# A change to a kernel

A Trainium2 kernel in raw Bass. Each change is traced through the code before it is run; then its result is given, and at the end why.

## The inputs

From the reference program:

~~~python
kernel_name = 'mk_xattn_ffn_d4_seqx_r8_e91ff7'
~~~

The reference program's inputs, by name, type and shape:

~~~text
x: float32 [128, 64, 128]
ctx_1024: float32 [128, 64, 128]
mask_Bx1xSxS2_if1: int32 [128, 1, 64, 64]
mask_Bx1x1xS2_bk0: bool [128, 1, 1, 64]
mask_Bx1xSxS2_ik1: int32 [128, 1, 64, 64]
mask_BxSxS2_ik1: int32 [128, 64, 64]
L0_xattn_W_q: float32 [128, 128]
L0_xattn_b_q: float32 [128]
L0_xattn_W_k: float32 [128, 128]
L0_xattn_b_k: float32 [128]
L0_xattn_W_v: float32 [128, 128]
L0_xattn_b_v: float32 [128]
L0_xattn_W_o: float32 [128, 128]
L0_xattn_b_o: float32 [128]
L0_ffn_gate_w: float32 [128, 8]
L0_ffn_gate_b: float32 [8]
L0_ffn_expert_w: float32 [8, 128, 128]
L0_ffn_expert_b: float32 [8, 128]
L1_xattn_Wq: float32 [128, 128]
L1_xattn_Wk: float32 [128, 128]
L1_xattn_Wv: float32 [128, 128]
L1_xattn_Wo: float32 [128, 128]
L1_xattn_rel_bias: float32 [16, 32]
L1_ffn_gate_w: float32 [2, 128]
L1_ffn_w1: float32 [2, 128, 512]
L1_ffn_b1: float32 [2, 512]
L1_ffn_w2: float32 [2, 512, 128]
L1_ffn_b2: float32 [2, 128]
L1_ffn_sw1: float32 [128, 512]
L1_ffn_sb1: float32 [512]
L1_ffn_sw2: float32 [512, 128]
L1_ffn_sb2: float32 [128]
L2_xattn_Wq: float32 [128, 128]
L2_xattn_bq: float32 [128]
L2_xattn_Wk: float32 [128, 128]
L2_xattn_bk: float32 [128]
L2_xattn_Wv: float32 [128, 128]
L2_xattn_bv: float32 [128]
L2_xattn_Wo: float32 [128, 128]
L2_xattn_bo: float32 [128]
L2_ffn_router_w: float32 [7, 128]
L2_ffn_routing_bias: float32 [7]
L2_ffn_sw1: float32 [352, 128]
L2_ffn_sw2: float32 [128, 352]
L2_ffn_sw3: float32 [352, 128]
L2_ffn_ew1: float32 [7, 352, 128]
L2_ffn_ew2: float32 [7, 128, 352]
L2_ffn_ew3: float32 [7, 352, 128]
L3_xattn_gamma: float32 [128]
L3_xattn_beta: float32 [128]
L3_ffn_Wq: float32 [4, 128, 128]
L3_ffn_bq: float32 [4, 128]
L3_ffn_Wk: float32 [4, 128, 128]
L3_ffn_bk: float32 [4, 128]
L3_ffn_Wv: float32 [4, 128, 128]
L3_ffn_bv: float32 [4, 128]
L3_ffn_Wg1: float32 [128, 128]
L3_ffn_bg1: float32 [128]
L3_ffn_Wg2: float32 [128, 4]
L3_ffn_bg2: float32 [4]
L3_ffn_Wo: float32 [128, 128]
L3_ffn_bo: float32 [128]
~~~

## The kernel

This version passes the check below. Parts that the changes do not touch are left out, as marked.

~~~python
from contextlib import ExitStack
import itertools
import math
import numpy as np
import concourse.bass as bass
from concourse import mybir
ALU = mybir.AluOpType
ACT = mybir.ActivationFunctionType
AX = mybir.AxisListType
F32 = mybir.dt.float32
F32R = mybir.dt.float32r
BF16 = mybir.dt.bfloat16
I32 = mybir.dt.int32
U8 = mybir.dt.uint8
P = 128
S = 64
B2 = 2
H = 16
DH = P // H
RING = 4
EPS = 1e-5
MASKED = -(2.0 ** 100)
def wait(eng, sem, n, last=None):
    if isinstance(n, int):
        if last is not None:
            n = min(n, last)
        if n <= 0:
            return
    eng.wait_ge(sem, n)
# ... lines 30 to 51 left out
    c.nc, c.NT = nc, NT
    c.sb = lambda name, shape, dt=F32: ctx.enter_context(nc.sbuf_tensor(name, shape, dt))
    c.x = c.sb("x_all", [P, NT, P])
    c.stats = c.sb("ln_stats", [P, NT, 6])
    c.rstd = c.sb("ln_rstd", [P, NT])
    c.nmr = c.sb("ln_neg_mean_rstd", [P, NT])
    c.ln_tmp = c.sb("ln_tmp", [P, 3, NT])
    c.ident = c.sb("ident", [P, P])
# ... lines 60 to 63 left out
        block = ctx.enter_context(c.nc.Block())
# ... lines 65 to 84 left out
def load_weights(c, parts, sems):
    with ExitStack() as ctx:
        block = ctx.enter_context(c.nc.Block())
        s_sp, s_act = sems("weights_sp"), sems("weights_act")
        half = (len(parts) + 1) // 2
        @block.sync
        def _(sp):
            for dst, src in parts[:half]:
                sp.dma_start(dst, src).then_inc(s_sp, 16)
            sp.wait_ge(s_sp, 16 * half)
        @block.scalar
        def _(act):
            for dst, src in parts[half:]:
                act.dma_start(dst, src).then_inc(s_act, 16)
            if parts[half:]:
                act.wait_ge(s_act, 16 * (len(parts) - half))
def load_x(c, x_dram, parts, sems, rel=None):
    NT = c.NT
    CH = 8
    with ExitStack() as ctx:
        block = ctx.enter_context(c.nc.Block())
        landed = [sems(f"x_landed{q}") for q in range(NT // CH)]
        stats_made, weights_landed = sems("x_stats_made"), sems("weights_landed")
        if rel:
            table = ctx.enter_context(c.nc.sbuf_tensor("rel_table", [H, 32], F32))
            line = ctx.enter_context(c.nc.sbuf_tensor("rel_line", [H, 2 * S], F32))
            bias = ctx.enter_context(c.nc.sbuf_tensor("rel_bias", [P, H, S], F32))
# ... lines 112 to 118 left out
        def _(sp):
            for q in range(NT // CH):
                sp.dma_start(c.x[:, q * CH:(q + 1) * CH, :],
                             x_dram[q * CH * P:(q + 1) * CH * P, :].rearrange("(t p) d -> p t d", p=P)
                             ).then_inc(landed[q], 16)
        @block.scalar
        def _(act):
            if rel:
                act.dma_start(table[:, :], rel["dram"]).then_inc(loaded, 16)
            for dst, src in parts:
                act.dma_start(dst, src).then_inc(weights_landed, 16)
            if parts:
                act.wait_ge(weights_landed, 16 * len(parts))
        @block.gpsimd
        def _(pool):
            if rel:
# ... lines 135 to 143 left out
                for b in range(B2):
                    pool.dma_start(bias[S * b:S * b + S, :, :],
# ... lines 146 to 148 left out
        def _(dve):
# ... lines 150 to 156 left out
            for q in range(NT // CH):
                dve.wait_ge(landed[q], 16)
                for t in range(q * CH, (q + 1) * CH):
                    dve.bn_stats(c.stats[:, t, :], c.x[:, t, :]).then_inc(stats_made, 1)
            if rel:
                dve.wait_ge(spread, 16 * B2)
                dve.tensor_copy(rel["parts"][0:S, :, :], bias[0:S, :, :]).then_inc(split, 1)
                dve.tensor_copy(high[S:P, :, :], bias[S:P, :, :]).then_inc(split, 1)
                dve.wait_ge(split, 2)
                dve.tensor_tensor(rel["parts"][S:P, :, :], bias[S:P, :, :], high[S:P, :, :], ALU.subtract
# ... lines 167 to 176 stand in the diff
        @block.vector
        def _(dve):
            dve.tensor_tensor(mean, mean_e, mean_o, ALU.add).then_inc(step, 1)
            dve.tensor_tensor(diff, mean_e, mean_o, ALU.subtract).then_inc(step, 1)
            dve.tensor_tensor(var, m2_e, m2_o, ALU.add).then_inc(step, 1)
            dve.wait_ge(step, 3)
            dve.scalar_tensor_tensor(out=diff, in0=diff, scalar=P / 4.0, in1=diff,
# ... lines 184 to 191 stand in the diff
            dve.scalar_tensor_tensor(out=c.nmr[:, :], in0=mean, scalar=-0.5, in1=c.rstd[:, :],
                                     op0=ALU.mult, op1=ALU.mult).then_inc(step, 1)
            dve.wait_ge(step, 7)
        @block.scalar
        def _(act):
            act.wait_ge(var_made, 1)
            act.activation(diff, var, ACT.Sqrt).then_inc(root_made, 1)
def attention(c, name, sems, w, mask=None, key_mask=False, rel=None, scale=1.0, ctxT=None, q_bias=None, k_bias=None,
              v_bias_col=None, out_bias=None, moe=None):
    nc, NT = c.nc, c.NT
    DEPTH = 8
    NE = 4 if moe else 1
    masked = mask is not None
    with ExitStack() as ctx:
        sb = lambda n, shape, dt=F32: ctx.enter_context(nc.sbuf_tensor(f"{name}_{n}", shape, dt))
        pb = lambda n, shape: ctx.enter_context(nc.psum_tensor(f"{name}_{n}", shape, F32))
        sem = lambda n: sems(f"{name}_{n}")
        xhat = sb("xhat", [P, RING, P])
        xT = sb("xT", [P, RING, NE, P])
        ctx_sb = None if moe else sb("ctxT", [P, RING, P])
# ... lines 212 to 216 left out
        less = sb("less_max", [P, 2, H, S])
        PT = sb("probs_T", [P, 2, 8, P])
# ... lines 219 to 222 left out
            M_raw = sb("mask_raw", [P, RING, S], U8 if key_mask else I32)
            Mb = sb("mask_bias", [P, RING, S], BF16)
# ... lines 225 to 228 left out
        psO = pb("O", [P, 512])
        ON, Y = 256, 256
        ctx_loaded = [] if moe else [sem(f"ctx_loaded{r}") for r in range(RING)]
        mask_loaded = [sem(f"mask_loaded{r}") for r in range(RING)] if masked else []
        xhat_made, xT_done, xT_kept = sem("xhat_made"), sem("xT_done"), sem("xT_kept")
# ... lines 234 to 237 left out
        o_done, rden_made, on_made = sem("o_done"), sem("rden_made"), sem("on_made")
        oT_done, oT_kept, y_done = sem("oT_done"), sem("oT_kept"), sem("y_done")
        x_based, x_summed, stats_made, zeroed = sem("x_based"), sem("x_summed"), sem("stats_made"), sem("zeroed")
        def at(i, r, lag):
            u = i - lag
            if not isinstance(u, int) or 0 <= u < NT:
                yield u, (r - lag) % RING
        def turns(u, s, n):
            return (u - s) * (n // RING) + n
        block = ctx.enter_context(nc.Block())
# ... lines 248 to 495 left out
    nc, NT = c.nc, c.NT
    DEPTH = 8
    FILL = 1e-9
    with ExitStack() as ctx:
        sb = lambda n, shape, dt=F32: ctx.enter_context(nc.sbuf_tensor(f"{name}_{n}", shape, dt))
        pb = lambda n, shape: ctx.enter_context(nc.psum_tensor(f"{name}_{n}", shape, F32))
        sem = lambda n: sems(f"{name}_{n}")
        xhat, xT = sb("xhat", [P, RING, P]), sb("xT", [P, RING, P])
        ctx_sb = sb("ctxT", [P, RING, P])
# ... lines 505 to 507 left out
        M_raw = sb("mask_raw", [P, RING, S], I32)
        W = sb("weights", [P, RING, H, S])
        X = sb("X", [P, 2, P])
        psS, psX = pb("S", [P, 4, 512]), pb("psX", [P, B2, 512])
        psTQK, psVY = pb("TQK", [P, 512]), pb("VY", [P, 512])
        Q, K, Y = P, 2 * P, P
        ctx_loaded = [sem(f"ctx_loaded{r}") for r in range(RING)]
        mask_loaded = [sem(f"mask_loaded{r}") for r in range(RING)]
        cleared, xhat_made, xT_done, xT_kept = sem("cleared"), sem("xhat_made"), sem("xT_done"), sem("xT_kept")
# ... lines 517 to 519 left out
        y_done, x_based, x_summed, stats_made = sem("y_done"), sem("x_based"), sem("x_summed"), sem("stats_made")
        def at(i, r, lag):
            u = i - lag
            if not isinstance(u, int) or 0 <= u < NT:
                yield u, (r - lag) % RING
        def turns(u, s):
            return (u - s) * 4 + 16
        block = ctx.enter_context(nc.Block())
        @block.sync
        def _(sp):
            def step(i, r):
                for u, s in at(i, r, 0):
                    wait(sp, qk_done, u - 3)
                    sp.dma_start(ctx_sb[:, s, :], ctxT[:, bass.ds(u * P, P)]).then_inc(ctx_loaded[s], 16)
                    wait(sp, w_made, u - 3)
                    sp.dma_start(M_raw[:, s, :], mask[bass.ds(u * P, P), :]).then_inc(mask_loaded[s], 16)
            run_steps(sp, NT, DEPTH, RING, step)
# ... lines 537 to 663 left out
def split_weights(c, name, parts, sems, whole=()):
# ... lines 665 to 671 left out
        block = ctx.enter_context(nc.Block())
        hi_made, lo_made = sems(name + "_hi"), sems(name + "_lo")
        @block.scalar
        def _(act):
            for t, (shape, _, hi, lo) in zip(staged, parts):
                act.activation(hi, t[tuple(slice(None) for _ in shape)], ACT.Copy).then_inc(hi_made, 1)
        @block.vector
        def _(dve):
            for i, (t, (shape, _, hi, lo)) in enumerate(zip(staged, parts)):
                dve.wait_ge(hi_made, i + 1)
                dve.tensor_tensor(lo, t[tuple(slice(None) for _ in shape)], hi, ALU.subtract).then_inc(lo_made, 1)
            dve.wait_ge(lo_made, len(parts))
# ... lines 684 to 687 left out
GT = 4
# ... lines 689 to 693 left out
        self.xhat = ctx.enter_context(nc.sbuf_tensor(name + "_xhat", [P, 2, GT, P], F32))
# ... lines 695 to 697 left out
        self.xhat_made, self.xT_done = sems(name + "_xhat_made"), sems(name + "_xT_done")
# ... lines 699 to 726 left out
    def at(i, r, lag):
        u = i - lag
        if not isinstance(u, int) or 0 <= u < NG:
            yield u, (r - lag) % 2
    return at
def gate_logits(c, name, sems, gate, bias, E, r=None):
    nc, NT, NG = c.nc, c.NT, c.NT // GT
# ... lines 734 to 741 left out
        block = ctx.enter_context(nc.Block())
        at = steps_of(NG)
        @block.scalar
        def _(act):
            def step(i, r_):
                for u, s in at(i, r_, 0):
                    if not r:
                        wait(act, turned, (u - 1) * GT)
                    for k in range(GT):
                        t = u * GT + k
                        out = r.xhat[:, t, :] if r else xhat[:, s, k, :]
                        act.activation(out, c.x[:, t, :], ACT.Identity, bias=c.nmr[:, bass.ds(t, 1)],
                                       scale=c.rstd[:, bass.ds(t, 1)]).then_inc(normed, 1)
            run_steps(act, NG, 4, 2, step)
# ... lines 756 to 778 left out
            def step(i, r_):
                for u, s in at(i, r_, 1):
                    wait(dve, turned, (u + 1) * GT)
                    wait(dve, l_done, (u - 1) * GT)
                    dve.tensor_copy(xT[:, s, :], psT[:, s, :]).then_inc(kept, 1)
# ... lines 784 to 796 left out
def soft_moe(c, name, sems, ew_hi, ew_lo, eb_blocks, E=8, THRESHOLD=0.1, HALF=4):
    nc, NT, NG = c.nc, c.NT, c.NT // GT
    with ExitStack() as ctx:
        block = ctx.enter_context(nc.Block())
        red = ctx.enter_context(nc.sbuf_tensor(name + "_red", [P, NT], F32))
        less, ex, step = sems(name + "_less"), sems(name + "_exp"), sems(name + "_gates")
# ... lines 803 to 820 left out
        def _(act):
            act.wait_ge(less, 1)
            act.activation(L, L, ACT.Exp).then_inc(ex, 1)
# ... lines 824 to 836 left out
        e_done, summed, stats_made = sems(name + "_e_done"), sems(name + "_summed"), sems(name + "_stats")
        added = sems(name + "_added")
        parts_made, folded, parts_summed = sems(name + "_parts_made"), sems(name + "_folded"), sems(name + "_psummed")
        block = ctx.enter_context(nc.Block())
        at = steps_of(NG)
# ... lines 842 to 958 left out
def routed_relu(c, name, sems, gd, w1, b1, w2, out_bias, HC=4):
    nc, NT, NG = c.nc, c.NT, c.NT // GT
# ... lines 961 to 963 left out
        sb = lambda n, shape, dt=F32: ctx.enter_context(nc.sbuf_tensor(f"{name}_{n}", shape, dt))
        pb = lambda n, shape: ctx.enter_context(nc.psum_tensor(f"{name}_{n}", shape, F32))
        sem = lambda n: sems(f"{name}_{n}")
# ... lines 967 to 970 left out
        psD, psH, psY, psO = pb("D", [P, N4]), pb("H", [P, 2, N4]), pb("Y", [P, 2, N4]), pb("O", [P, N4])
# ... lines 972 to 974 left out
        used, y_done, y_kept, o_done = sem("used"), sem("y_done"), sem("y_kept"), sem("o_done")
        based, summed, stats_made, split0 = sem("based"), sem("summed"), sem("stats"), sem("split0")
        block = ctx.enter_context(nc.Block())
        at = steps_of(NG)
# ... lines 979 to 1050 left out
            def step(i, r):
                for q in range(UNITS):
                    for u, s in at(i, r, 1):
                        n = u * UNITS + q
                        if q % 3:
                            wait(pool, hh_made, n + 1)
                            wait(pool, used, n - 2)
                            pool.tensor_tensor(hl[:, q % 3, :], h[:, q % 3, :], hh[:, q % 3, :], ALU.subtract
                                               ).then_inc(hl_pool, 1)
# ... lines 1060 to 1112 left out
        block = ctx.enter_context(c.nc.Block())
        zero_made, loaded = sems(name + "_zero"), sems(name + "_weights")
        @block.gpsimd
        def _(pool):
            pool.memset(zero[:, :], 0.0).then_inc(zero_made, 1)
        @block.scalar
        def _(act):
            for dst, src in parts:
                act.dma_start(dst, src).then_inc(loaded, 16)
            act.wait_ge(loaded, 16 * len(parts))
        @block.sync
        def _(sp):
            sp.wait_ge(zero_made, 1)
            for g in range(r.groups):
                sp.dma_start(r.sorted_x[g * N4:g * N4 + N4, :].rearrange("(t p) d -> p t d", p=P),
                             zero[:, :].rearrange("p (t d) -> p t d", d=P)).then_inc(r.zeroed, 16)
def route_tokens(c, name, sems, r, E):
    nc, NT = c.nc, c.NT
    NR = r.groups
    MOST = -(-NT * P // N4)
    with ExitStack() as ctx:
        sb = lambda n, shape, dt=F32: ctx.enter_context(nc.sbuf_tensor(f"{name}_{n}", shape, dt))
        sem = lambda n: sems(f"{name}_{n}")
# ... lines 1136 to 1138 left out
        before, one = sb("before", [P, P], BF16), sb("one", [P, P], BF16)
# ... lines 1140 to 1149 left out
        clipped, sig, step, const = sem("clipped"), sem("sigmoid"), sem("route"), sem("const")
        hot_made, counted = sem("hot_made"), sem("counted")
        block = ctx.enter_context(nc.Block())
        L = c.logits[:, :, 0:E]
# ... lines 1154 to 1156 left out
        def _(sp):
            sp.wait_ge(r.zeroed, 16 * NR)
# ... lines 1159 to 1172 left out
        def _(act):
            act.wait_ge(clipped, 1)
            act.activation(L, L, ACT.Sigmoid).then_inc(sig, 1)
        @block.tensor
        def _(pe):
            pe.wait_ge(const, CONSTS)
            pe.matmul(psI[:, 0:2], before[:, :], one[:, 0:2], start=True, stop=True)
            pe.wait_ge(hot_made, 1)
            rhs = hot_bf[:, :, :].rearrange("p t e -> p (t e)")
            pe.matmul(psW[:, :], before[:, :], rhs, start=True, stop=True)
            pe.matmul(psC[:, :], one[:, :], rhs, start=True, stop=True).then_inc(counted, 1)
# ... lines 1184 to 1229 left out
def swiglu(c, name, sems, r, routed, IP):
    nc, NT = c.nc, c.NT
# ... lines 1232 to 1234 left out
    with ExitStack() as ctx:
        f = Front(c, name, ctx, sems)
        sb = lambda n, shape, dt=F32: ctx.enter_context(nc.sbuf_tensor(f"{name}_{n}", shape, dt))
        pb = lambda n, shape: ctx.enter_context(nc.psum_tensor(f"{name}_{n}", shape, F32))
        sem = lambda n: sems(f"{name}_{n}")
# ... lines 1240 to 1243 left out
        psA, psG, psY, psO = pb("A", [P, 2, N4]), pb("G", [P, 2, N4]), pb("Y", [P, 2, N4]), pb("O", [P, N4])
        a_done, a_kept, h_made = sem("a_done"), sem("a_kept"), sem("h_made")
        hh_made, hl_made, used = sem("hh_made"), sem("hl_made"), sem("used")
        y_kept, o_done, o_kept = sem("y_kept"), sem("o_done"), sem("o_kept")
# ... lines 1248 to 1258 left out
        block = ctx.enter_context(nc.Block())
        at = steps_of(NG)
# ... lines 1261 to 1305 left out
        def _(pe):
# ... lines 1307 to 1317 left out
            def step(i, r_):
                for q in range(IC):
# ... lines 1320 to 1337 left out
                    if q == 1:
                        for u, s in at(i, r_, 1):
# ... lines 1340 to 1344 left out
                            for k in range(GT):
                                mm = pe.transpose(f.psT[:, P * k:P * k + P], f.xhat[:, s, k, :], c.ident[:, :])
                            mm.then_inc(f.xT_done, 1)
                for u, s in at(i, r_, 3):
                    wait(pe, y_kept, u + 1)
                    wait(pe, o_kept, u if routed else u * GT)
                    for k in range(GT):
                        mm = pe.transpose(psO[:, P * k:P * k + P], yT[:, s, P * k:P * k + P], c.ident[:, :])
# ... lines 1353 to 1390 left out
        def _(dve):
            def weights_lo(s, part):
                dve.tensor_tensor(wl[:, s, part], w[:, s, part], wh[:, s, part], ALU.subtract).then_inc(w_lo, 1)
# ... lines 1394 to 1397 left out
            def hidden_lo(u, s, q):
# ... lines 1399 to 1401 left out
                dve.tensor_tensor(hl[:, z, :], h[:, z, :], hh[:, z, :], ALU.subtract).then_inc(hl_made, 1)
            def step(i, r_):
# ... lines 1404 to 1407 left out
                for q in range(IC):
                    for u, s in at(i, r_, 2):
# ... lines 1410 to 1412 left out
                        dve.tensor_tensor(h[:, z, :], psG[:, z, :], act_sb[:, z, :], ALU.mult).then_inc(h_made, 1)
                        if q and not routed:
                            hidden_lo(u, s, q - 1)
                    if q == 0 and not routed:
                        for u, s in at(i, r_, 3):
                            hidden_lo(u, s, IC - 1)
                        for u, s in at(i, r_, 0):
                            f.vector_norm(dve, u, s)
                    if q == 1:
                        for u, s in at(i, r_, 1):
# ... lines 1423 to 1426 left out
                                weights_lo(s, W2)
                for u, s in at(i, r_, 3):
                    wait(dve, o_done, u + 1)
                    if routed:
                        wait(dve, y_stored[s], (u - s) * 8)
                        dve.tensor_copy(y_out[:, s].rearrange("p t d -> p (t d)"), psO[:, :]).then_inc(o_kept, 1)
                    else:
                        for k in range(GT):
                            t = u * GT + k
                            dve.scalar_tensor_tensor(out=c.x[:, t, :], in0=psO[:, P * k:P * k + P],
# ... lines 1437 to 1527 stand in the diff
                        for b in range(B2):
                            half = slice(S * b, S * b + S)
# ... lines 1530 to 1595 stand in the diff
            block = ctx.enter_context(nc.Block())
# ... lines 1597 to 1608 stand in the diff
                    pool.tensor_tensor(o4, o4, gamma.unsqueeze(1).broadcast_to([P, GT, P]), ALU.mult
                                       ).then_inc(scaled, 1)
# ... lines 1611 to 1617 stand in the diff
                    dve.wait_ge(summed, u + 1)
                    for k in range(GT):
                        dve.bn_stats(c.stats[:, u * GT + k, :], c.x[:, u * GT + k, :]).then_inc(stats2, 1)
                dve.wait_ge(stats2, NT)
def mixture_gates(c, name, sems, wg1, bg1, wg2, bg2, bias_w, scratch, moe, scale, E=4, TOP_K=2):
    nc, NT = c.nc, c.NT
    NB = B2 * NT
    with ExitStack() as ctx:
        sb = lambda n, shape, dt=F32: ctx.enter_context(nc.sbuf_tensor(f"{name}_{n}", shape, dt))
        pb = lambda n, shape: ctx.enter_context(nc.psum_tensor(f"{name}_{n}", shape, F32))
        sem = lambda n: sems(f"{name}_{n}")
# ... lines 1629 to 1631 left out
        rows, pooled, hidden = sb("pooled_rows", [P, P]), sb("pooled", [P, NB]), sb("hidden", [P, NB])
        lg, red, rank = sb("lg", [NB, E]), sb("red", [NB, 1]), sb("rank", [NB, E])
        pair, tie, w, wT = sb("pair", [NB, E, E]), sb("tie", [NB, E, E]), sb("w", [NB, E]), sb("wT", [E, NB])
        earlier = sb("earlier", [NB, E, E])
        psP, psH, psL, psW, psB = (pb("P", [P, 512]), pb("Hd", [P, 512]), pb("L", [P, 512]), pb("W", [P, 512]),
# ... lines 1637 to 1642 left out
        block = ctx.enter_context(nc.Block())
        @block.gpsimd
        def _(pool):
            run = chain(pool, const)
            pool.memset(mean_rstd[:, :], 0.0).then_inc(cleared, 1)
            pool.memset(every[:, :], 1.0).then_inc(cleared, 1)
            for b in range(B2):
                for half in range(B2):
                    run(pool.memset(mean_of[S * half:S * half + S, b:b + 1], 1.0 / S if half == b else 0.0))
            for e in range(E):
                for j in range(E):
                    run(pool.memset(earlier[:, e, j:j + 1], 1.0 if j < e else 0.0))
# ... lines 1655 to 1691 left out
        def _(pe):
# ... lines 1693 to 1697 left out
            for t in range(NT):
                q = t % 4
                mm = pe.matmul(psP[32 * q:32 * q + 32, 0:P], mean_rstd[:, 32 * t:32 * t + 32], c.x[:, t, :],
# ... lines 1701 to 1716 left out
        def _(act):
            act.wait_ge(pooled_done, 1)
            act.activation(rows[:, :], psP[:, 0:P], ACT.Copy).then_inc(rows_kept, 1)
            act.wait_ge(turned, 1)
            act.activation(pooled[:, :].rearrange("p (k q b) -> p q k b", q=4, b=B2),
                           psW[:, 0:P].rearrange("p (q k b) -> p q k b", q=4, b=B2), ACT.Copy).then_inc(act_done, 1)
            act.wait_ge(pe_done, 1)
            act.activation(hidden[:, :], psH[:, 0:NB], ACT.Relu, bias=bg1).then_inc(act_done, 1)
            act.wait_ge(exp_in, 1)
            act.activation(lg[:, :], lg[:, :], ACT.Exp).then_inc(act_done, 1)
        @block.sync
        def _(sp):
            sp.wait_ge(w_made, 1)
            sp.dma_start(scratch[0:NB, :], w[:, :]).then_inc(written, 16)
            sp.wait_ge(written, 16)
            sp.dma_start(moe["w_rep"][:, :, :, :],
                         bass.AP(scratch.tensor, 0, [[0, P], [B2 * E, NT], [E, B2], [1, E]])).then_inc(spread, 16)
            sp.wait_ge(spread, 16)
def store_x(c, out, sems):
    NT = c.NT
    with ExitStack() as ctx:
        block = ctx.enter_context(c.nc.Block())
        stored = sems("x_stored")
        @block.sync
        def _(sp):
            CH = 8
            for q in range(NT // CH):
                sp.dma_start(out[q * CH * P:(q + 1) * CH * P, :].rearrange("(t p) d -> p t d", p=P),
                             c.x[:, q * CH:(q + 1) * CH, :]).then_inc(stored, 16)
            sp.wait_ge(stored, 16 * (NT // CH))
# ... lines 1747 to 1750 left out
def program(nc, a, out, NT, stages):
    with ExitStack() as outer:
        c = Core()
        in_use = []
        def sems(name):
            in_use.append(nc.alloc_semaphore(name=name))
            return in_use[-1]
        def free_semaphores():
            nc.all_engine_barrier()
            nc.clear_and_free_semaphores(in_use)
            nc.all_engine_barrier()
            in_use.clear()
# ... lines 1763 to 1768 left out
            def sb(n, shape, dt=F32):
                return ctx.enter_context(nc.sbuf_tensor(f"{name}_w_{n}", shape, dt))
# ... lines 1771 to 1780 left out
                def _(dve):
                    dve.tensor_scalar(dst, src, SC, None, ALU.mult).then_inc(done, 1)
                    dve.wait_ge(done, 1)
# ... lines 1784 to 1789 left out
            def sb(n, shape, dt=F32):
                return c.sb(f"{name}_w_{n}", shape, dt)
# ... lines 1792 to 1803 left out
        if "L1a" in stages:
            sb, take, parts = early("L1a")
            w = projections(take, "L1_xattn_W{}")
            rel = {"flip": sb("flip", [P, P], F32R), "parts": sb("rel_parts", [P, H, S], F32R),
                   "dram": a["L1_xattn_rel_bias"],
                   "scratch": nc.dram_tensor("rel_scratch", [H, 2 * S], F32, kind="Internal").ap()}
# ... lines 1810 to 1860 left out
                    def _(pool):
                        pool.memset(eb[:, :, :], 0.0).then_inc(cleared, 1)
                        pool.wait_ge(cleared, 1)
# ... lines 1864 to 1877 left out
        if "L1f" in stages:
            free_semaphores()
            ctx, sb, take, parts = stage("L1f")
            with ctx:
                HID = a["L1_ffn_w1"].shape[2]
                HC = HID // P
# ... lines 1884 to 1888 left out
                for q in range(U):
                    bias = a["L1_ffn_b1"][q // HC - 1] if q >= HC else a["L1_ffn_sb1"]
# ... lines 1891 to 1904 left out
                with ExitStack() as pctx:
# ... lines 1906 to 1909 left out
                    def _(dve):
                        run = chain(dve, done)
                        run(dve.tensor_tensor(ob[0][:, :], ob[0][:, :], ob[1][:, :], ALU.add))
                        run(dve.tensor_tensor(ob[0][:, :], ob[0][:, :], ob[2][:, :], ALU.add))
                        run(dve.tensor_tensor(gd[:, :], g[:, 1:2], g[:, 0:1], ALU.subtract))
                        run(dve.tensor_copy(gdh[:, :], gd[:, 0:1].broadcast_to([P, P])))
                        run(dve.tensor_tensor(gdl[:, :], gd[:, 0:1].broadcast_to([P, P]), gdh[:, :], ALU.subtract))
                layernorm_scales(c, "L1f", sems)
                routed_relu(c, "L1f", sems, (gdh[:, :], gdl[:, :]), (w1h, w1l), b1, (w2h, w2l), ob[0][:, :], HC)
        if "L2a" in stages:
            free_semaphores()
            w, bq, bk, bv, bo, bqs = L2a_set
            scaled("L2a", bqs[:, :], bq[:, :])
            layernorm_scales(c, "L2a", sems)
            linear_attention(c, "L2a", sems, w, a["mask2_T"], SC, a["ctx_T"], bqs[:, :], bk[:, :], bv[:, :],
                             bo[:, :])
        if "L2f" in stages:
            free_semaphores()
            ctx, sb, take, parts = stage("L2f")
            with ctx:
# ... lines 1930 to 1936 left out
                r.expert_w, r.shared_w = a["L2_ffn_w"], a["L2_ffn_w"][E * P:(E + 1) * P, :]
                r.sorted_x = nc.dram_tensor("sorted_x", [r.groups * N4, P], F32, kind="Internal").ap()
                r.sorted_y = nc.dram_tensor("sorted_y", [r.groups * N4, P], F32, kind="Internal").ap()
                r.xhat = sb("xhat_all", [P, NT, P])
                r.place, r.weight_row = sb("place", [P, NT], I32), sb("weight_row", [P, r.groups], I32)
                r.w_routed, r.w_shared = sb("w_routed", [P, NT]), sb("w_shared", [P, NT])
                r.zeroed = sems("L2f_zeroed")
                clear_sorted(c, "L2f_clear", sems, r, sb("zero", [P, N4]), parts)
                layernorm_scales(c, "L2f", sems)
                gate_logits(c, "L2f_gate", sems, gw[:, :], rb[:, :], E, r)
# ... lines 1947 to 1959 stand in the diff
            layernorm_scales(c, "L3f", sems)
            mixture_gates(c, "L3f_gate", sems, wg1[:, :], bg1[:, :], wg2[:, :], bg2[0:B2 * NT, :], bias_w,
                          nc.dram_tensor("gate_scratch", [P, a["L3_ffn_Wq"].shape[0]], F32, kind="Internal").ap(), moe, SC)
            attention(c, "L3f", sems, w, moe=moe, scale=SC, out_bias=bo[:, :])
        store_x(c, out, sems)
def layout(inp):
    T = np.ascontiguousarray
    d = {}
    d["x"] = inp["x"].reshape(-1, P)
    d["ctx"] = inp["ctx_1024"].reshape(-1, P)
    d["ctx_T"] = T(d["ctx"].T)
# ... lines 1971 to 1973 left out
    d["mask3"] = inp["mask_BxSxS2_ik1"].reshape(-1, S)
# ... lines 1975 to 1981 left out
    I = inp["L2_ffn_sw1"].shape[0]
    IC = -(-I // P)
    rows = []
    for w1, w3, w2 in [*zip(inp["L2_ffn_ew1"], inp["L2_ffn_ew3"], inp["L2_ffn_ew2"]),
# ... lines 1986 to 1988 left out
        rows.append(np.concatenate([*up, down], axis=1))
    d["L2_ffn_w"] = np.concatenate(rows, axis=0)
# ... lines 1991 to 2003 left out
~~~

## The check

Each version is built for the chip and then run in the instruction-level simulator with its race detector on. The run must end, and the outputs must be finite and agree with the reference within bounds. A version can fail by a data race, a semaphore race, a deadlock, NaN or inf, wrong values, a read of memory that it has not written, or a refusal by the build. The simulator fills memory that was never written with NaN and refuses most reads of bytes that still belong to an earlier tile.

## Change 1, to the kernel above

~~~diff
--- before.py
+++ after.py
@@ -167,10 +167,11 @@
                                   ).then_inc(split, 1)
                 dve.wait_ge(split, 3)
             dve.wait_ge(stats_made, NT)
-def layernorm_scales(c, name, sems):
+def layernorm_scales(c, name, sems, den=None):
     with ExitStack() as ctx:
         block = ctx.enter_context(c.nc.Block())
         step, var_made, root_made = sems(name + "_ln"), sems(name + "_var"), sems(name + "_root")
+        eps_made = None if den is None else sems(name + "_eps")
         st = c.stats
         mean_e, m2_e, mean_o, m2_o = st[:, :, 1], st[:, :, 2], st[:, :, 4], st[:, :, 5]
         mean, diff, var = c.ln_tmp[:, 0, :], c.ln_tmp[:, 1, :], c.ln_tmp[:, 2, :]
@@ -184,8 +185,17 @@
                                      op0=ALU.mult, op1=ALU.mult).then_inc(step, 1)
             dve.wait_ge(step, 4)
             dve.tensor_tensor(var, var, diff, ALU.add).then_inc(step, 1)
-            dve.wait_ge(step, 5)
-            dve.tensor_scalar(var, var, 1.0 / P, EPS, ALU.mult, ALU.add).then_inc(var_made, 1)
+            if den is None:
+                dve.wait_ge(step, 5)
+                dve.tensor_scalar(var, var, 1.0 / P, EPS, ALU.mult, ALU.add).then_inc(var_made, 1)
+            else:
+                dve.scalar_tensor_tensor(out=c.rstd[:, :], in0=den, scalar=EPS, in1=den, op0=ALU.mult, op1=ALU.mult
+                                         ).then_inc(eps_made, 1)
+                dve.wait_ge(step, 5)
+                dve.wait_ge(eps_made, 1)
+                dve.scalar_tensor_tensor(out=var, in0=var, scalar=1.0 / P, in1=c.rstd[:, :], op0=ALU.mult,
+                                         op1=ALU.add).then_inc(var_made, 1)
+                dve.wait_ge(var_made, 1)
             dve.wait_ge(root_made, 1)
             dve.reciprocal(c.rstd[:, :], diff).then_inc(step, 1)
             dve.wait_ge(step, 6)
@@ -1437,91 +1447,85 @@
                                                      scalar=r.w_shared[:, bass.ds(t, 1)], in1=c.x[:, t, :],
                                                      op0=ALU.mult, op1=ALU.add).then_inc(o_kept, 1)
             run_steps(dve, NG, 4, 2, step)
-def add_routed(c, name, sems, r):
+def gather_attention(c, name, sems, r, ctx_dram, ctxT, mask, gamma, beta, scale):
     nc, NT = c.nc, c.NT
-    BATCH = 8
-    with ExitStack() as ctx:
-        gathered = [sems(f"{name}_gathered{q}") for q in range(NT // BATCH)]
-        summed, stats_made = sems(name + "_summed"), sems(name + "_stats")
-        block = ctx.enter_context(nc.Block())
-        @block.gpsimd
-        def _(pool):
-            for t in range(NT):
-                pool.indirect_dma_start(r.xhat[:, t, :], None, r.sorted_y,
-                                        bass.IndirectOffsetOnAxis(ap=r.place[:, t:t + 1], axis=0)
-                                        ).then_inc(gathered[t // BATCH], 16)
-        @block.vector
-        def _(dve):
-            for q in range(NT // BATCH):
-                dve.wait_ge(gathered[q], 16 * BATCH)
-                for t in range(q * BATCH, (q + 1) * BATCH):
-                    dve.scalar_tensor_tensor(out=c.x[:, t, :], in0=r.xhat[:, t, :], scalar=r.w_routed[:, t:t + 1],
-                                             in1=c.x[:, t, :], op0=ALU.mult, op1=ALU.add).then_inc(summed, 1)
-                dve.wait_ge(summed, (q + 1) * BATCH)
-                for t in range(q * BATCH, (q + 1) * BATCH):
-                    dve.bn_stats(c.stats[:, t, :], c.x[:, t, :]).then_inc(stats_made, 1)
-            dve.wait_ge(stats_made, NT)
-def context_attention(c, name, sems, ctx_dram, ctxT, mask, gamma, beta, scale):
-    nc, NT = c.nc, c.NT
-    DEPTH = 8
+    DEPTH, GR = 16, 8
     with ExitStack() as octx:
-        o_all = octx.enter_context(nc.sbuf_tensor(name + "_o_all", [P, NT, P], F32))
+        o_all = octx.enter_context(nc.sbuf_tensor(name + "_o_all", [P, NT, P + 1], F32))
         with ExitStack() as ctx:
             sb = lambda n, shape, dt=F32: ctx.enter_context(nc.sbuf_tensor(f"{name}_{n}", shape, dt))
             pb = lambda n, shape: ctx.enter_context(nc.psum_tensor(f"{name}_{n}", shape, F32))
             sem = lambda n: sems(f"{name}_{n}")
             xhat, xT = sb("xhat", [P, RING, P]), sb("xT", [P, RING, P])
-            kT, v = sb("ctxT", [P, RING, P]), sb("ctx", [P, RING, P])
-            m_raw, mb = sb("mask_raw", [P, RING, S], I32), sb("mask_bias", [P, RING, S])
+            kT, v = sb("ctxT", [P, RING, P]), sb("ctx", [S, RING, B2, P + 1])
+            m_raw, mb = sb("mask_raw", [P, GR, S], I32), sb("mask_bias", [P, GR, S])
             sc, less = sb("scores", [P, RING, S]), sb("less_max", [P, RING])
-            pr, prT = sb("probs", [P, RING, P]), sb("probs_T", [P, RING, P])
-            den, inv = sb("den", [P, RING]), sb("inv_den", [P, RING])
+            pr, prT = sb("probs", [P, RING, S]), sb("probs_T", [S, RING, P])
+            xs, tmp, root = sb("x_stats", [P, GR, 6]), sb("x_tmp", [P, 3, GR]), sb("x_root", [P, GR])
             psX, psS, psP, psO = (pb("X", [P, 2, 512]), pb("S", [P, 2, 512]), pb("P", [P, 2, 512]),
                                   pb("O", [P, 2, 512]))
-            k_loaded = [sem(f"ctxT_loaded{r}") for r in range(RING)]
-            v_loaded = [sem(f"ctx_loaded{r}") for r in range(RING)]
-            m_loaded = [sem(f"mask_loaded{r}") for r in range(RING)]
-            zeroed, xhat_made, xT_done, xT_kept = sem("zeroed"), sem("xhat_made"), sem("xT_done"), sem("xT_kept")
+            k_loaded = [sem(f"ctxT_loaded{q}") for q in range(RING)]
+            v_loaded = [sem(f"ctx_loaded{q}") for q in range(RING)]
+            m_loaded, ones_made, gathered = sem("mask_loaded"), sem("ones_made"), sem("gathered")
+            x_summed, x_stats, x_step = sem("x_summed"), sem("x_stats"), sem("x_step")
+            var_made, root_made, scales_made = sem("var_made"), sem("root_made"), sem("scales_made")
+            xhat_made, xT_done, xT_kept = sem("xhat_made"), sem("xT_done"), sem("xT_kept")
             mb_made, s_done, scored, max_made = sem("mb_made"), sem("s_done"), sem("scored"), sem("max_made")
             p_made, pT_done, pT_kept, o_done = sem("p_made"), sem("pT_done"), sem("pT_kept"), sem("o_done")
-            den_made, o_kept, stats_made = sem("den_made"), sem("o_kept"), sem("stats")
+            o_kept, o_stats = sem("o_kept"), sem("o_stats")
             block = ctx.enter_context(nc.Block())
-            def at(i, r, lag):
+            def at(i, r_, lag):
                 u = i - lag
                 if not isinstance(u, int) or 0 <= u < NT:
-                    yield u, (r - lag) % RING
+                    yield u, (r_ - lag) % RING, (r_ - lag) % GR
             def turns(u, s):
                 return (u - s) * 4 + 16
+            def group(u, g, n):
+                return (u - g) * (n // GR) + n
             @block.sync
             def _(sp):
-                def step(i, r):
-                    for u, s in at(i, r, 0):
-                        rows = bass.ds(u * P, P)
+                def step(i, r_):
+                    for u, s, g in at(i, r_, 7):
                         wait(sp, s_done, u - 3)
-                        sp.dma_start(kT[:, s, :], ctxT[:, rows]).then_inc(k_loaded[s], 16)
-                        wait(sp, mb_made, u - 3)
-                        sp.dma_start(m_raw[:, s, :], mask[rows, :]).then_inc(m_loaded[s], 16)
-                    for u, s in at(i, r, 3):
+                        sp.dma_start(kT[:, s, :], ctxT[:, bass.ds(u * P, P)]).then_inc(k_loaded[s], 16)
+                    for u, s, g in at(i, r_, 10):
                         wait(sp, o_done, u - 3)
-                        sp.dma_start(v[:, s, :], ctx_dram[bass.ds(u * P, P), :]).then_inc(v_loaded[s], 16)
-                run_steps(sp, NT, DEPTH, RING, step)
+                        sp.dma_start(v[:, s, :, 0:P], ctx_dram[bass.ds(u * P, P), :].rearrange(
+                            "(b t) d -> t b d", b=B2)).then_inc(v_loaded[s], 16)
+                    for u, s, g in at(i, r_, 3):
+                        if g == 0:
+                            wait(sp, mb_made, group(u, g, 8) - 8)
+                            sp.dma_start(m_raw[:, :, :], mask[bass.ds(u * P, GR * P), :].rearrange(
+                                "(t p) k -> p t k", p=P)).then_inc(m_loaded, 16)
+                run_steps(sp, NT, DEPTH, GR, step)
             @block.gpsimd
             def _(pool):
-                pool.memset(pr[:, :, :], 0.0).then_inc(zeroed, 1)
+                pool.memset(v[:, :, :, P:P + 1], 1.0).then_inc(ones_made, 1)
+                for t in range(NT):
+                    if t % GR == 0 and t:
+                        pool.wait_ge(gathered, 16 * t)
+                    pool.indirect_dma_start(r.xhat[:, t, :], None, r.sorted_y,
+                                            bass.IndirectOffsetOnAxis(ap=r.place[:, t:t + 1], axis=0)
+                                            ).then_inc(gathered, 16)
             @block.tensor
             def _(pe):
-                def step(i, r):
-                    for u, s in at(i, r, 6):
+                pe.wait_ge(ones_made, 1)
+                def step(i, r_):
+                    for u, s, g in at(i, r_, 14):
                         wait(pe, pT_kept, u + 1)
                         wait(pe, v_loaded[s], turns(u, s))
                         wait(pe, o_kept, u - 1)
-                        pe.matmul(psO[:, s % 2, 0:P], prT[:, s, :], v[:, s, :], start=True, stop=True
-                                  ).then_inc(o_done, 1)
-                    for u, s in at(i, r, 4):
+                        wait(pe, o_stats, u - 1)
+                    for u, s, g in at(i, r_, 13):
                         wait(pe, p_made, u + 1)
                         wait(pe, pT_kept, u - 1)
-                        pe.transpose(psP[:, s % 2, 0:P], pr[:, s, :], c.ident[:, :]).then_inc(pT_done, 1)
-                    for u, s in at(i, r, 2):
+                    for u, s, g in at(i, r_, 10):
+                        wait(pe, xhat_made, u + 1)
+                        wait(pe, xT_kept, u - 1)
+                        pe.transpose(psX[:, s % 2, 0:P], xhat[:, s, :], c.ident[:, :]).then_inc(xT_done, 1)
+                    for u, s, g in at(i, r_, 13):
+                        pe.transpose(psP[0:S, s % 2, 0:P], pr[:, s, :], c.ident[:, :]).then_inc(pT_done, 1)
+                    for u, s, g in at(i, r_, 11):
                         wait(pe, k_loaded[s], turns(u, s))
                         wait(pe, xT_kept, u + 1)
                         wait(pe, scored, u - 1)
@@ -1530,66 +1534,103 @@
                             mm = pe.matmul(psS[half, s % 2, 0:S], xT[:, s, half], kT[:, s, half],
                                            start=True, stop=True, skip_group_check=True)
                         mm.then_inc(s_done, 1)
-                    for u, s in at(i, r, 1):
-                        wait(pe, xhat_made, u + 1)
-                        wait(pe, xT_kept, u - 1)
-                        pe.transpose(psX[:, s % 2, 0:P], xhat[:, s, :], c.ident[:, :]).then_inc(xT_done, 1)
-                run_steps(pe, NT, DEPTH, RING, step)
+                    for u, s, g in at(i, r_, 14):
+                        for b in range(B2):
+                            half = slice(S * b, S * b + S)
+                            mm = pe.matmul(psO[half, s % 2, 0:P + 1], prT[:, s, half], v[:, s, b, :],
+                                           start=True, stop=True, skip_group_check=True)
+                        mm.then_inc(o_done, 1)
+                run_steps(pe, NT, DEPTH, GR, step)
             @block.scalar
             def _(act):
-                act.wait_ge(zeroed, 1)
-                def step(i, r):
-                    for u, s in at(i, r, 4):
-                        wait(act, pT_done, u + 1)
-                        wait(act, o_done, u - 3)
-                        act.activation(prT[:, s, :], psP[:, s % 2, 0:P], ACT.Copy).then_inc(pT_kept, 1)
-                    for u, s in at(i, r, 3):
+                def step(i, r_):
+                    for u, s, g in at(i, r_, 12):
                         wait(act, max_made, u + 1)
                         wait(act, pT_done, u - 3)
-                        wait(act, den_made, u - 3)
-                        for b in range(B2):
-                            half = slice(S * b, S * b + S)
-                            last = act.activation(pr[half, s, half], sc[half, s, :], ACT.Exp,
-                                                  bias=less[half, s:s + 1], accum_out=den[half, s:s + 1])
-                        last.then_inc(p_made, 1)
-                    for u, s in at(i, r, 1):
+                        act.activation(pr[:, s, :], sc[:, s, :], ACT.Exp, bias=less[:, s:s + 1]).then_inc(p_made, 1)
+                    for u, s, g in at(i, r_, 10):
                         wait(act, xT_done, u + 1)
                         wait(act, s_done, u - 3)
                         act.activation(xT[:, s, :], psX[:, s % 2, 0:P], ACT.Copy).then_inc(xT_kept, 1)
-                run_steps(act, NT, DEPTH, RING, step)
+                    for u, s, g in at(i, r_, 13):
+                        wait(act, pT_done, u + 1)
+                        wait(act, o_done, u - 3)
+                        act.activation(prT[:, s, :], psP[0:S, s % 2, 0:P], ACT.Copy).then_inc(pT_kept, 1)
+                    for u, s, g in at(i, r_, 15):
+                        wait(act, o_done, u + 1)
+                        act.activation(o_all[:, u, :], psO[:, s % 2, 0:P + 1], ACT.Copy).then_inc(o_kept, 1)
+                    for u, s, g in at(i, r_, 9):
+                        wait(act, scales_made, group(u, g, 8))
+                        wait(act, xT_done, u - 3)
+                        act.activation(xhat[:, s, :], c.x[:, u, :], ACT.Identity, bias=c.nmr[:, bass.ds(u, 1)],
+                                       scale=c.rstd[:, bass.ds(u, 1)]).then_inc(xhat_made, 1)
+                    for u, s, g in at(i, r_, 7):
+                        if g == 0:
+                            wait(act, var_made, group(u, g, 8))
+                            act.activation(root[:, :], tmp[:, 2, :], ACT.Sqrt).then_inc(root_made, 8)
+                run_steps(act, NT, DEPTH, GR, step)
             @block.vector
             def _(dve):
-                def step(i, r):
-                    for u, s in at(i, r, 7):
-                        wait(dve, o_done, u + 1)
-                        wait(dve, den_made, u + 1)
-                        dve.tensor_scalar(o_all[:, u, :], psO[:, s % 2, 0:P], inv[:, s:s + 1], None, ALU.mult
-                                          ).then_inc(o_kept, 1)
-                        wait(dve, o_kept, u + 1)
-                        dve.bn_stats(c.stats[:, u, :], o_all[:, u, :]).then_inc(stats_made, 1)
-                    for u, s in at(i, r, 2):
+                mean, diff, var = tmp[:, 0, :], tmp[:, 1, :], tmp[:, 2, :]
+                def step(i, r_):
+                    for u, s, g in at(i, r_, 8):
+                        if g == 0:
+                            n = group(u, g, 8)
+                            rstd, nmr = c.rstd[:, bass.ds(u, GR)], c.nmr[:, bass.ds(u, GR)]
+                            wait(dve, root_made, n)
+                            dve.reciprocal(rstd, root[:, :]).then_inc(x_step, 3)
+                            wait(dve, x_step, n)
+                            dve.scalar_tensor_tensor(out=nmr, in0=mean, scalar=-0.5, in1=rstd,
+                                                     op0=ALU.mult, op1=ALU.mult).then_inc(scales_made, 8)
+                    for u, s, g in at(i, r_, 11):
                         wait(dve, s_done, u + 1)
                         wait(dve, p_made, u - 3)
-                        wait(dve, mb_made, u + 1)
+                        wait(dve, mb_made, group(u, g, 8))
                         dve.scalar_tensor_tensor(out=sc[:, s, :], in0=psS[:, s % 2, 0:S], scalar=scale,
-                                                 in1=mb[:, s, :], op0=ALU.mult, op1=ALU.add).then_inc(scored, 1)
-                    for u, s in at(i, r, 0):
-                        wait(dve, xT_done, u - 3)
-                        dve.tensor_scalar(xhat[:, s, :], c.x[:, u, :], c.rstd[:, bass.ds(u, 1)],
-                                          c.nmr[:, bass.ds(u, 1)], ALU.mult, ALU.add).then_inc(xhat_made, 1)
-                        wait(dve, m_loaded[s], turns(u, s))
-                        dve.tensor_scalar(mb[:, s, :], m_raw[:, s, :], 0.0, MASKED, ALU.is_equal, ALU.mult
-                                          ).then_inc(mb_made, 1)
-                    for u, s in at(i, r, 2):
+                                                 in1=mb[:, g, :], op0=ALU.mult, op1=ALU.add).then_inc(scored, 1)
+                    for u, s, g in at(i, r_, 0):
+                        wait(dve, gathered, group(u, g, 16 * GR))
+                        dve.scalar_tensor_tensor(out=c.x[:, u, :], in0=r.xhat[:, u, :],
+                                                 scalar=r.w_routed[:, bass.ds(u, 1)], in1=c.x[:, u, :],
+                                                 op0=ALU.mult, op1=ALU.add).then_inc(x_summed, 1)
+                    for u, s, g in at(i, r_, 0):
+                        wait(dve, x_summed, u + 1)
+                        if g == 0:
+                            wait(dve, x_step, group(u, g, 8) - 8)
+                    for u, s, g in at(i, r_, 11):
                         wait(dve, scored, u + 1)
                         dve.tensor_reduce(less[:, s:s + 1], sc[:, s, :], AX.X, ALU.max, negate=True
                                           ).then_inc(max_made, 1)
-                    for u, s in at(i, r, 4):
-                        wait(dve, p_made, u + 1)
-                        dve.reciprocal(inv[:, s:s + 1], den[:, s:s + 1]).then_inc(den_made, 1)
-                run_steps(dve, NT, DEPTH, RING, step)
-                dve.wait_ge(stats_made, NT)
-        layernorm_scales(c, name + "_o", sems)
+                    for u, s, g in at(i, r_, 10):
+                        if g == 0:
+                            wait(dve, m_loaded, group(u, g, 16))
+                            wait(dve, scored, u)
+                            dve.tensor_scalar(mb[:, :, :], m_raw[:, :, :], 0.0, MASKED, ALU.is_equal, ALU.mult
+                                              ).then_inc(mb_made, 8)
+                    for u, s, g in at(i, r_, 0):
+                        dve.bn_stats(xs[:, g, :], c.x[:, u, :]).then_inc(x_stats, 1)
+                    for u, s, g in at(i, r_, 15):
+                        wait(dve, o_done, u + 1)
+                        dve.bn_stats(c.stats[:, u, :], psO[:, s % 2, 0:P]).then_inc(o_stats, 1)
+                    for u, s, g in at(i, r_, 7):
+                        if g == 0:
+                            n = group(u, g, 8)
+                            mean_e, m2_e, mean_o, m2_o = xs[:, :, 1], xs[:, :, 2], xs[:, :, 4], xs[:, :, 5]
+                            wait(dve, x_stats, u + GR)
+                            wait(dve, scales_made, n - 8)
+                            dve.tensor_tensor(diff, mean_e, mean_o, ALU.subtract).then_inc(x_step, 1)
+                            dve.tensor_tensor(var, m2_e, m2_o, ALU.add).then_inc(x_step, 1)
+                            dve.tensor_tensor(mean, mean_e, mean_o, ALU.add).then_inc(x_step, 1)
+                            wait(dve, x_step, n - 5)
+                            dve.scalar_tensor_tensor(out=diff, in0=diff, scalar=P / 4.0, in1=diff,
+                                                     op0=ALU.mult, op1=ALU.mult).then_inc(x_step, 1)
+                            wait(dve, x_step, n - 4)
+                            dve.tensor_tensor(var, var, diff, ALU.add).then_inc(x_step, 1)
+                            wait(dve, x_step, n - 3)
+                            dve.tensor_scalar(var, var, 1.0 / P, EPS, ALU.mult, ALU.add).then_inc(var_made, 8)
+                run_steps(dve, NT, DEPTH, GR, step)
+                dve.wait_ge(o_stats, NT)
+        layernorm_scales(c, name + "_o", sems, o_all[:, :, P])
         with ExitStack() as ctx:
             normed, scaled, summed = sems(name + "_normed"), sems(name + "_scaled"), sems(name + "_summed")
             based, stats2 = sems(name + "_based"), sems(name + "_stats2")
@@ -1597,12 +1638,12 @@
             @block.scalar
             def _(act):
                 with act.Fori(0, NT) as t:
-                    act.activation(o_all[:, t, :], o_all[:, t, :], ACT.Identity, bias=c.nmr[:, bass.ds(t, 1)],
+                    act.activation(o_all[:, t, 0:P], o_all[:, t, 0:P], ACT.Identity, bias=c.nmr[:, bass.ds(t, 1)],
                                    scale=c.rstd[:, bass.ds(t, 1)]).then_inc(normed, 1)
             @block.gpsimd
             def _(pool):
                 with pool.Fori(0, NT // GT) as u:
-                    o4 = o_all[:, bass.ds(u * GT, GT), :]
+                    o4 = o_all[:, bass.ds(u * GT, GT), 0:P]
                     x4 = c.x[:, bass.ds(u * GT, GT), :]
                     pool.tensor_tensor(x4, x4, beta.unsqueeze(1).broadcast_to([P, GT, P]), ALU.add)
                     pool.wait_ge(normed, (u + 1) * GT)
@@ -1611,7 +1652,7 @@
             @block.vector
             def _(dve):
                 with dve.Fori(0, NT // GT) as u:
-                    o4 = o_all[:, bass.ds(u * GT, GT), :]
+                    o4 = o_all[:, bass.ds(u * GT, GT), 0:P]
                     x4 = c.x[:, bass.ds(u * GT, GT), :]
                     dve.wait_ge(scaled, u + 1)
                     dve.tensor_tensor(x4, x4, o4, ALU.add).then_inc(summed, 1)
@@ -1947,13 +1988,10 @@
                 route_tokens(c, "L2f_route", sems, r, E)
                 swiglu(c, "L2f_shared", sems, r, False, IP)
                 swiglu(c, "L2f_routed", sems, r, True, IP)
-                add_routed(c, "L2f_add", sems, r)
-        if "L3a" in stages:
-            free_semaphores()
-            gamma, beta = L3a_set
-            layernorm_scales(c, "L3a", sems)
-            context_attention(c, "L3a", sems, a["ctx"], a["ctx_T"], a["mask3"], gamma[:, :], beta[:, :],
-                              P ** -0.5)
+                free_semaphores()
+                gamma, beta = L3a_set
+                gather_attention(c, "L3a", sems, r, a["ctx"], a["ctx_T"], a["mask3"], gamma[:, :], beta[:, :],
+                                 P ** -0.5)
         if "L3f" in stages:
             free_semaphores()
             w, bo, wg1, wg2, bg1, bg2, bias_w, moe = L3f_set
~~~

### Trace

1. Hunks in order.
- `layernorm_scales` gains `den` and the semaphore `eps_made`. With `den`, DVE writes `EPS*den*den` into `c.rstd` and adds it to `var/P`.
- `add_routed` and `context_attention` merge into `gather_attention`, with `DEPTH, GR = 16, 8`.
- `o_all` becomes `[P,NT,P+1]`, `v` becomes `[S,RING,B2,P+1]` with a ones column, and `pr`/`prT` shrink. `m_raw`/`mb` hold 8 tiles. `xs`, `tmp`, `root` are new.
- The four `gathered{q}` semaphores become one `gathered`. `m_loaded` becomes one semaphore.
- Pool issues the gathers. PE, ACT and DVE get new lags, and ACT and DVE both read `psO`.
- The tail slices `o_all[..., 0:P]`.
- `program` calls `gather_attention` inside the L2f context after `free_semaphores()`.

2. NT. `psP[32*q:32*q+32]` with `q = t % 4`, and 128 pooled rows split as `(q k b)` with `NB = B2*NT`, suggest NT = 64 or less. `NT // CH` with CH = 8 makes NT a multiple of 8. The name `ctx_1024` does not fix it. Whether a second and third group exist depends on NT; the trace assumes several. `run_steps` and the block-exit ordering are left out.

3. `gathered`, producer side. Pool issues t = 0..7 with `.then_inc(gathered, 16)`. At t = 8 it does `pool.wait_ge(gathered, 16 * t)` = 128, then issues t = 8..15, waits 256, and so on. For Pool's own wait at 128, only eight DMAs are issued, so the count is unambiguous.

4. `gathered`, consumer side. DVE lag 0 waits `group(u, g, 16*GR)` = (u−g)·16 + 128: 128 for u = 0..7, 256 for u = 8..15. Can batch 2's increments help to meet 128? They are issued only after Pool has itself seen 128, which needs all of batch 1 landed. The Trainium skill, "DMA: Bandwidth & Descriptors", warns that two DMAs in flight on one semaphore can fill a count early; here the batches never overlap, so 128·(q+1) always means batch q complete. Pool's wait closes it. The gather writes `r.xhat[:, t]`, a distinct tile per t, after the barrier in `free_semaphores()`.

5. `x_step` counts per group, n = 8 for group 0. The lag-7 block runs at i = 7 after the lag-0 `bn_stats` of u = 7 in the same step, so `x_stats >= 8` is reachable. Three increments give 3 = n−5. The square gives 4 = n−4, the add gives 5 = n−3, then `var_made` += 8. ACT at i = 7 waits 8 and writes `root`, giving `root_made` 8. DVE at i = 8 adds 3 with the reciprocal, giving 8 = n, then `scales_made` 8. Group 1 (n = 16) gives 11, 12, 13, 16. The counts agree.

6. Reuse of `xs`, `tmp`, `root`.
- `bn_stats(xs[:,0])` at i = 8 follows `wait x_step, group−8` = 8, so the three reads of `xs` are complete. Slots g = 1..7 come later on the same engine.
- At i = 15 the `tmp` writes follow `wait scales_made, 8`, which covers the `mean` read.
- The Sqrt read of `var` is covered by DVE's `root_made` wait at i = 8.
- ACT rewrites `root` at i = 15 after `var_made` 16, which DVE raises after its `x_step` 8 wait.
- ACT reads `c.x[:,u]` after `scales_made`, which follows `x_stats`, which follows `x_summed`.

7. Mask. SP at i = 3 waits `mb_made` 0 and loads. DVE at i = 10 waits `m_loaded` 16 and raises `mb_made` to 8. SP at i = 11 (u = 8) waits 8, then reloads; `group(8,0,16)` = 32 matches. Is `mb` overwritten early? At i = 18 DVE issues the scores of u = 7 first, then `wait(dve, scored, 8)` precedes the write. The scores of u = 8 wait `mb_made` 16. Can the reload's increments meet the wait for 16? The reload is issued after `mb_made` 8, which follows that wait, so they cannot.

8. Deadlock check at step i.
- PE waits `pT_kept` for ACT step i−1, `o_kept`/`o_stats` for tile i−16 (step i−1), and `p_made`, `xhat_made` from step i−1.
- ACT step i needs `max_made` for u = i−12 (DVE step i−1), and `xT_done`, `pT_done` of PE step i. It also needs `o_done` u = i−15 (PE step i−1).
- DVE needs `s_done` of PE step i, whose scores wait `xT_kept` for tile i−11 (ACT step i−1).
- ACT's lag-7 Sqrt waits on DVE's end of step i, which needs only PE step i; DVE step i+1 waits for that Sqrt.
- SP's `s_done >= u−3` at lag 7 is tile i−11, from PE step i, which needs the kT loaded at SP step i−4.

No cycle forms. `turns` still gives 16 per slot turn with s mod 4.

9. `psO`. PE writes `psO[half, s%2, 0:P+1]` for tile u after `o_kept >= u−1` and `o_stats >= u−1`, so both readers of tile u−2 are finished. The readers of tile u are:
- ACT, lag 15: `wait(act, o_done, u + 1)`, then `act.activation(o_all[:, u, :], psO[:, s % 2, 0:P + 1], ACT.Copy)`.
- DVE, lag 15: `wait(dve, o_done, u + 1)`, then `dve.bn_stats(c.stats[:, u, :], psO[:, s % 2, 0:P])`.

Both read bank `s%2` on all 128 partitions. Does anything order them? DVE never waits on `o_kept`, and ACT never waits on `o_stats`.

10. Indirect order for u = 0, i = 15.
- DVE's earlier waits in step 15 on other engines' work are `s_done` 5, `p_made` 1, `gathered` and `o_done` 1. `s_done` 5 is PE step 15, which waited on ACT's step-14 increments only. ACT's copy is in its step 15, so it is not yet implied complete.
- ACT's waits before the copy are `max_made` 4 (DVE step 14) and PE step 15, whose `scored` wait is for tile 2. `bn_stats` lies later in DVE step 15.

Neither read precedes the other, and the same holds for every u up to NT−1. The Trainium skill, "PSUM — Partial Sum Buffer", states that two engines on one bank and quadrant at once raise a collision, ScalarE read against VectorE read included. In the removed code only DVE read `psO`.

11. Remaining places.
- `psX` and `psP` are read by ACT only and `psS` by DVE only, each guarded by `u−1` waits.
- The O matmuls have K = 64 with operands at partition 0 and outputs at partitions 0 and 64; 129 fp32 columns fit one bank.
- The ones column is covered by `pe.wait_ge(ones_made, 1)`.
- LN of o/den equals (o−mean)/sqrt(var + eps·den²), which matches the new `den` path. After the max subtraction den ≥ 1.
- `c.rstd` is rewritten after `root_made`, which follows `var_made`.

12. Weighing. The counts, buffer reuse and arithmetic close. The unordered ACT and DVE reads of one `psO` bank first arise at step 15 for tile 0 and recur on every tile. The forecast is a PSUM bank conflict reported as a data race. The main doubt is whether the detector counts read against read.

Verdict before the run: it fails with a data race (chance of passing: 30 in 100).

### Result

The version failed with a data race.

~~~text
PsumBankConflict: PSUM bank conflict (core 0): DVE READ(L3a_O) and the earlier Activation READ(L3a_O) both use PSUM bank 6, partitions 0-31, and nothing orders them: the earlier instruction is Activation instruction #2609 and engine DVE is only synchronized with Activation instructions through #2605.
Prior Instruction I-17002 : ACT Activation wait:S[L3a_o_done]>=1 out=[dt.float32@L3a_o_all_set:[[8256, 128], [1, 129]]] in=[dt.float32@L3a_O_set:[[1024, 128], [1, 129]], 0, 1, 0] func=ActivationFunctionType.Copy  update:S[L3a_o_kept]++1
Current Instruction I-17694 : DVE BNStats wait:S[L3a_o_done]>=1 out=[dt.float32@ln_stats_set:[[384, 128], [1, 6]]] in=[dt.float32@L3a_O_set:[[1024, 128], [1, 128]]]  update:S[L3a_o_stats]++1
~~~

## Trying a fix

Steps 9 and 10 of the trace found this: the message's Activation #2609 is the `o_all` copy, I-17694 is `bn_stats`, both released by `L3a_o_done>=1` on bank 6. DVE must wait on `o_kept` as well; the reverse wait would delay PE's supplier ACT.

~~~diff
--- before.py
+++ after.py
@@ -1612,4 +1612,5 @@
                     for u, s, g in at(i, r_, 15):
                         wait(dve, o_done, u + 1)
+                        wait(dve, o_kept, u + 1)
                         dve.bn_stats(c.stats[:, u, :], psO[:, s % 2, 0:P]).then_inc(o_stats, 1)
                     for u, s, g in at(i, r_, 7):
~~~

Tile u's statistics now start after its copy, and the next copy on that bank follows PE's `o_stats` wait, so both directions are ordered. The new wait needs ACT's copy in step i, which needs PE step i and DVE step i-1 only, so no cycle forms. `o_kept` rises by one per tile, which matches `u + 1`. What remains is a fault hidden behind this one, in the group counts or the later layernorm. Chance of passing: 87 in 100.

The patched version passed the check.

The pass bears out the missing order: DVE's `wait(dve, o_kept, u + 1)` puts the copy of each tile before its `bn_stats`. The patch cures the fault, although the patched version was not run on a chip. It gives up the overlap of the two `psO` reads, and DVE's later work in the step now also waits for the copy. The `o_done` wait before it is now implied. The merge of the blocks and the read of `psO` by `bn_stats` stay.

## Why change 1 failed

The rule comes from the Trainium skill, "PSUM — Partial Sum Buffer": two engines may not use one bank and quadrant at once, even when both only read. In the earlier kernel DVE alone read `psO`, so its wait on the matmul was enough.

A chip would be harmed when the reads overlap: that page reports status 1004 and mostly wrong read data (not run here).

The trace in hindsight. The forecast was right. Steps 9 and 10 decided it.

Step 8 is false in "which needs only PE step i": DVE's step 15 also waits on `p_made` 1 and `gathered` 256. Neither forms a cycle, and nor does the added wait for ACT's copy in the patched version.

Step 2 guessed NT; the stride 8256 over 129 columns gives 64. Step 1 is false in "The four `gathered{q}` semaphores": `NT // BATCH` with `BATCH = 8` and NT = 64 makes eight. Nothing in the forecast rests on that count. The order of steps used in steps 5 to 10, and in the try's argument that no cycle forms, rests on the left-out `run_steps`.

The message settles step 12's doubt: read against read is reported. The trace named no second fault. The patched version keeps the single `gathered` semaphore of steps 3 and 4, which the simulator accepts.

To carry over. When a change gives a PSUM tile a second reading engine, check that a wait, direct or through other engines, orders the two reads wherever they share a bank and quadrant, or let one engine read the SBUF copy after a wait for that copy. A shared wait on the matmul's semaphore does not order ScalarE against VectorE on a bank and quadrant.
